# A change to a kernel

A Trainium2 kernel in raw Bass. Each change is traced through the code before it is run; then its result is given, and at the end why.

## The inputs

From the reference program:

~~~python
kernel_name = 'mk_xattn_ffn_d4_seqx_r4_5e1ba7'
~~~

The reference program's inputs, by name, type and shape:

~~~text
x: float32 [4, 1024, 256]
ctx_1024: float32 [4, 64, 256]
mask_BxSxS2_fk0: float32 [4, 1024, 64]
L0_ffn_centroids: float32 [8, 256]
L0_ffn_ln_g: float32 [256]
L0_ffn_ln_b: float32 [256]
L0_ffn_w1: float32 [8, 256, 1024]
L0_ffn_b1: float32 [8, 1024]
L0_ffn_w2: float32 [8, 1024, 256]
L0_ffn_b2: float32 [8, 256]
L1_xattn_Wq: float32 [256, 256]
L1_xattn_bq: float32 [256]
L1_xattn_Wk: float32 [256, 256]
L1_xattn_bk: float32 [256]
L1_xattn_Wv: float32 [256, 256]
L1_xattn_bv: float32 [256]
L1_xattn_Wo: float32 [256, 256]
L1_xattn_bo: float32 [256]
L1_ffn_Wr: float32 [256, 8]
L1_ffn_W1: float32 [8, 256, 1024]
L1_ffn_W2: float32 [8, 1024, 256]
L2_xattn_qkv_w: float32 [768, 256]
L2_xattn_qkv_b: float32 [768]
L2_xattn_sa_out_w: float32 [256, 256]
L2_xattn_sa_out_b: float32 [256]
L2_xattn_in_proj_w: float32 [768, 256]
L2_xattn_in_proj_b: float32 [768]
L2_xattn_mha_out_w: float32 [256, 256]
L2_xattn_mha_out_b: float32 [256]
L2_xattn_lin1_w: float32 [1024, 256]
L2_xattn_lin1_b: float32 [1024]
L2_xattn_lin2_w: float32 [256, 1024]
L2_xattn_lin2_b: float32 [256]
L2_xattn_ln1_g: float32 [256]
L2_xattn_ln1_b: float32 [256]
L2_xattn_ln2_g: float32 [256]
L2_xattn_ln2_b: float32 [256]
L2_xattn_ln3_g: float32 [256]
L2_xattn_ln3_b: float32 [256]
L2_ffn_weight: float32 [256, 256]
L2_ffn_gamma: float32 [256]
L2_ffn_beta: float32 [256]
L3_xattn_Wq: float32 [256, 256]
L3_xattn_bq: float32 [256]
L3_xattn_Wk: float32 [256, 256]
L3_xattn_bk: float32 [256]
L3_xattn_Wv: float32 [256, 256]
L3_xattn_bv: float32 [256]
L3_xattn_Wo: float32 [256, 256]
L3_xattn_bo: float32 [256]
L3_ffn_enc_W: float32 [256, 512]
L3_ffn_enc_b: float32 [512]
L3_ffn_s2c_W: float32 [512, 64]
L3_ffn_s2c_b: float32 [64]
L3_ffn_rW1: float32 [64, 64]
L3_ffn_rb1: float32 [64]
L3_ffn_rW2: float32 [64, 8]
L3_ffn_rb2: float32 [8]
L3_ffn_We1: float32 [8, 64, 256]
L3_ffn_be1: float32 [8, 256]
L3_ffn_We2: float32 [8, 256, 64]
L3_ffn_be2: float32 [8, 64]
L3_ffn_c2s_W: float32 [64, 512]
L3_ffn_c2s_b: float32 [512]
L3_ffn_dec_W: float32 [512, 256]
L3_ffn_dec_b: float32 [256]
L3_ffn_ln_g: float32 [256]
L3_ffn_ln_b: float32 [256]
~~~

## The kernel

This version passes the check below. Parts that the changes do not touch are left out, as marked.

~~~python
import numpy as np
import concourse.bass as bass
from concourse import mybir
from contextlib import ExitStack
FP32 = mybir.dt.float32
BF16 = mybir.dt.bfloat16
I32 = mybir.dt.int32
U32 = mybir.dt.uint32
ALU = mybir.AluOpType
ACT = mybir.ActivationFunctionType
AX = mybir.AxisListType.X
P = 128
B, S, D, KEYS = 4, 1024, 256, 64
T = B * S
TILES = T // P
TPB = S // P
DC = D // P
EXPERTS, F = 8, 1024
FC = F // P
LN_EPS = 1e-5
# ... lines 21 to 26 left out
def over_tiles(eng, body, lag, tiles=TILES):
    for u in range((tiles + lag + 1) // 2):
        body(u)
def wait_apart(nc, dve, sem, value, spare):
    at_least(dve, sem, value)
    if not isinstance(value, int):
        nc.vector.memset(spare, 0.0)
def at_least(eng, sem, value):
    if not (isinstance(value, int) and value <= 0):
        eng.wait_ge(sem, value)
def cols(t, w=D):
    return bass.ds(t * w, w)
def offsets(table):
    at, out = 0, {}
    for name, width in table:
        out[name] = (at, width)
        at += width
    return out, at
# ... lines 45 to 54 left out
ROWS = [(n, D) for n in ("ln_g0", "ln_b0", "bv1", "bo1", "bos2", "g1", "b1", "bv2", "bo2", "g2", "b2", "lin2_b",
# ... lines 56 to 64 left out
class Norm:
    def __init__(self, k, sb, sem, name):
        self.nc, self.neghalf, self.eps, self.spare = k.nc, k.neghalf, k.eps, k.spare
        self.st, self.mv, self.rstd = sb(name + "_st", [P, 12]), sb(name + "_mv", [P, 4]), sb(name + "_rstd", [P, 2])
        self.stats_done = sem(name + "_stats_done")
        self.rstd_done = sem(name + "_rstd_done")
        self.done = sem(name + "_done")
    def stats(self, dve, src, t, q):
        self.nc.vector.bn_stats(self.st[:, 6 * q:6 * q + 6], src).then_inc(self.stats_done, 1)
        wait_apart(self.nc, dve, self.stats_done, t * 2 + 1, self.spare)
        self.nc.vector.bn_aggr(self.mv[:, 2 * q:2 * q + 2], self.st[:, 6 * q:6 * q + 6]).then_inc(self.stats_done, 1)
    def power(self, pool, t, q):
        pool.wait_ge(self.stats_done, t * 2 + 2)
# ... lines 78 to 81 left out
        self.nc.gpsimd.tensor_tensor(self.rstd[:, q:q + 1], self.rstd[:, q:q + 1], self.neghalf,
                                     ALU.pow).then_inc(self.rstd_done, 1)
    def apply(self, dve, out, src, t, q):
        dve.wait_ge(self.rstd_done, t * 2 + 2)
        self.nc.vector.tensor_scalar(out, src, self.mv[:, 2 * q:2 * q + 1], self.rstd[:, q:q + 1],
                                     ALU.subtract, ALU.mult).then_inc(self.done, 1)
class Flip:
    def __init__(self, k, sem, name, bank):
        self.nc, self.ident, self.bank = k.nc, k.ident, bank
        self.turned, self.copied = sem(name + "_turned"), sem(name + "_copied")
    def turn(self, pe, src, t, pieces=DC):
        at_least(pe, self.copied, t)
        for c in range(pieces):
            last = self.nc.tensor.transpose(self.bank[:, c * P:(c + 1) * P], src(c), self.ident)
        last.then_inc(self.turned, 1)
    def copy(self, act, dst, t, pieces=DC):
        act.wait_ge(self.turned, t + 1)
        self.nc.scalar.activation(dst, self.bank[:, 0:pieces * P], ACT.Copy).then_inc(self.copied, 1)
def stage_tools(ctx, k, name):
    used = []
    def sb(n, shape, dtype=FP32):
        return ctx.enter_context(k.nc.sbuf_tensor(f"{name}_{n}", shape, dtype))
    def sem(n):
        used.append(k.nc.alloc_semaphore(f"{name}_{n}"))
        return used[-1]
    def clear():
        k.nc.clear_and_free_semaphores(used)
        k.nc.all_engine_barrier(sem_only=True)
    ctx.callback(clear)
    return sb, sem
# ... lines 112 to 117 stand in the diff
            if (at := lagged(u, par, lag, tiles)) is not None:
                step(*at)
GROUP = 256
GROUP0, GROUP1 = GROUP, 128
SORTED = T + (EXPERTS - 1) * GROUP1
def context_attention(k, rows, scores):
    nc, x, ps = k.nc, k.x, k.ps
    with ExitStack() as ctx:
        sb, sem = stage_tools(ctx, k, "ca")
        ln = Norm(k, sb, sem, "ln")
        h, hT = sb("h", [P, 2 * D]), sb("hT", [P, 2 * D])
# ... lines 129 to 132 left out
        flip = Flip(k, sem, "h", ps[0])
# ... lines 134 to 147 left out
        gain, shift = part_of(ROWS, k.rows, "ln_g0"), part_of(ROWS, k.rows, "ln_b0")
        centroids = k.part("centroids").rearrange("p (c e) -> p c e", c=DC)
        by_expert = scores[:, :].rearrange("p (e t) -> p e t", t=TILES)
        outer, inner = Norm(k, sb, sem, "outer"), Norm(k, sb, sem, "inner")
        n, nT = sb("n", [P, 2 * D]), sb("nT", [P, 2 * D])
        nflip = Flip(k, sem, "n", ps[1])
        rows_loaded = sem("rows_loaded")
        x_added = sem("x_added")
        affine = sem("affine")
# ... lines 157 to 160 left out
        with nc.Block() as block:
# ... lines 162 to 188 left out
            def _(pool):
# ... lines 190 to 199 left out
                def scale(t, q, _):
# ... lines 201 to 214 left out
            def _(dve):
# ... lines 216 to 219 left out
                def stats(t, q, _):
                    dve.wait_ge(tiles_loaded, t + 1)
                    ln.stats(dve, x[:, cols(t)], t, q)
                def apply(t, q, _):
                    at_least(dve, flip.turned, t - 1)
                    ln.apply(dve, h[:, q * D:(q + 1) * D], x[:, cols(t)], t, q)
# ... lines 226 to 247 left out
                def outer_stats(t, q, _):
                    wait_apart(nc, dve, x_done, t + 1, k.spare)
                    outer.stats(dve, x[:, cols(t)], t, q)
                def outer_apply(t, q, _):
                    outer.apply(dve, rows[:, cols(t)], x[:, cols(t)], t, q)
                    wait_apart(nc, dve, outer.done, t + 1, k.spare)
                    inner.stats(dve, rows[:, cols(t)], t, q)
                def inner_apply(t, q, _):
                    dve.wait_ge(x_added, t + 1)
                    at_least(dve, affine, t * 2 - 2)
                    at_least(dve, nflip.turned, t - 1)
                    at_least(dve, kept, t - 1)
                    inner.apply(dve, n[:, q * D:(q + 1) * D], rows[:, cols(t)], t, q)
# ... lines 261 to 325 left out
def flat(steps, tiles=TILES):
    for at in range(tiles + max(lag for lag, _ in steps)):
        for lag, step in steps:
            if 0 <= at - lag < tiles:
                step(at - lag, (at - lag) % 2, 0)
def head_attention(k, name, heads, table, buf, bq, bk, bv, bo, src, normalised, causal=False, loads=(), ahead=None, arrive=None):
    nc, ps, ident = k.nc, k.ps, k.ident
# ... lines 333 to 337 left out
    WIDE = heads * KEYS
    HALVES = WIDE // 512
    W = R + 2
    part = lambda n: part_of(table, buf, n).rearrange("p (c o) -> p c o", c=DC)
# ... lines 342 to 347 left out
    with ExitStack() as ctx:
        sb, sem = stage_tools(ctx, k, name)
# ... lines 350 to 355 left out
        hT, qT = sb("hT", [P, 2 * D]), sb("qT", [P, 2 * D])
# ... lines 357 to 360 left out
        ln = Norm(k, sb, sem, "ln") if normalised else None
        p_bank, hq_bank, mix_bank, o_bank = ps[G], ps[G + 1], ps[G + 2], ps[G + 3]
        flip, oflip = Flip(k, sem, "h", hq_bank), Flip(k, sem, "o", o_bank)
# ... lines 364 to 369 left out
        shifted = sem("shifted")
# ... lines 371 to 373 left out
        scaled = sem("scaled")
        projected = sem("projected")
        biased = sem("biased")
        added = sem("added")
        more_loaded = sem("more_loaded")
# ... lines 379 to 383 left out
        TURN = FIRST + (5 if ahead else 2)
        SCORE, MIX, OUT = TURN + 1, TURN + 2, TURN + 3
        KV = DC + 1 + B * DC + B + B + 1
        diagonal = ahead(k, sb, sem, src) if ahead else None
        arrival = arrive(k, sb, sem, src) if arrive else None
        with nc.Block() as block:
# ... lines 390 to 396 stand in the diff
                    arrival.load(sp)
            @block.tensor
            def _(pe):
                for m in range(DC):
                    for c in range(DC):
# ... lines 402 to 412 left out
                def turn_h(t, q, _):
                    at_least(pe, q_set, t * 2)
                    if normalised:
                        pe.wait_ge(ln.done, t + 1)
                        flip.turn(pe, lambda c: h[:, q * D + c * P:q * D + (c + 1) * P], t)
                    else:
                        pe.wait_ge(diagonal.affine, t * 2 + 2)
                        flip.turn(pe, lambda c: src[:, t * D + c * P:t * D + (c + 1) * P], t)
                def project_q(t, q, _):
                    pe.wait_ge(flip.copied, t + 1)
# ... lines 423 to 438 left out
                def turn_p(i):
                    def turn(t, q, _):
                        pe.wait_ge(exped, t + 1)
                        at_least(pe, p_copied, t * HALVES + i)
                        for j in range(4):
                            at = q * WIDE + i * 512 + j * P
                            last = nc.tensor.transpose(p_bank[:, j * P:(j + 1) * P], p[:, at:at + P], ident)
                        last.then_inc(p_turned, 1)
# ... lines 447 to 474 left out
            def _(pool):
                def power(t, q, _):
                    ln.power(pool, t, q)
# ... lines 478 to 543 left out
                def stats(t, q, _):
                    if arrival:
                        dve.wait_ge(arrival.added, t + 1)
                    ln.stats(dve, src[:, cols(t)], t, q)
                def apply(t, q, _):
                    at_least(dve, flip.turned, t - 1)
                    ln.apply(dve, h[:, q * D:(q + 1) * D], src[:, cols(t)], t, q)
# ... lines 551 to 576 left out
                    def copy(t, q, _):
                        act.wait_ge(p_turned, t * HALVES + i + 1)
                        at_least(act, mixed, t - 1)
                        at = q * WIDE + i * 512
                        nc.scalar.activation(pT[:, at:at + 512], p_bank[:, :], ACT.Copy).then_inc(p_copied, 1)
# ... lines 582 to 592 left out
def assigned_experts(k, scores):
    nc, ps, ident = k.nc, k.ps, k.ident
    NIB, ROUNDS = 15, 8
    SHARE = T // EXPERTS
    A = SHARE // P
    LO, HI = 32, 16
# ... lines 599 to 601 left out
        sb, sem = stage_tools(ctx, k, "ae")
# ... lines 603 to 609 left out
        equal, before = sb("equal", [P, TILES + 1], BF16), sb("before", [P, TILES + 1], BF16)
# ... lines 611 to 614 left out
        iota_i, iota, row_i, row = sb("iota_i", [P, LO], I32), sb("iota", [P, LO]), sb("row_i", [P, 1], I32), sb("row", [P, 1])
# ... lines 616 to 624 left out
        hid, res = sb("hid", [P, FC * SHARE]), sb("res", [P, A * D])
        b2 = sb("b2", [P, 2 * D])
# ... lines 627 to 635 left out
        turned, copied = sem("turned"), sem("copied")
        hid_made, hid_set = sem("hid_made"), sem("hid_set")
        res_made, res_copied, res_set = sem("res_made"), sem("res_copied"), sem("res_set")
# ... lines 639 to 808 left out
                def copy(e, c):
                    act.wait_ge(turned, e * DC + c + 1)
                    at_least(act, hid_made, e * FC)
                    nc.scalar.activation(rowsT[:, c * SHARE:(c + 1) * SHARE], turn_bank[:, :], ACT.Copy).then_inc(copied, 1)
# ... lines 813 to 841 left out
                def sums(e, r):
                    pe.wait_ge(counted, e * ROUNDS + r + 1)
                    nc.tensor.matmul(count_bank[:, 0:NIB], ones16[:, :], count[:, :], start=True, stop=True).then_inc(summed, 1)
# ... lines 845 to 933 left out
def place(k, rows, name, padded):
    nc, ps = k.nc, k.ps
    NG = SORTED // GROUP1
    HALF = (NG + 1) // 2
    with ExitStack() as ctx:
        sb, sem = stage_tools(ctx, k, name)
        PAD = TILES // 2
        bufs = [sb(f"scan{i}", [P, EXPERTS * (PAD + TILES)]) for i in range(2)]
        before, spread = sb("before", [P, EXPERTS * TILES]), sb("spread", [P, EXPERTS * TILES])
        totals, posf, base = sb("totals", [P, EXPERTS]), sb("posf", [P, TILES]), sb("base", [P, EXPERTS])
        size, sizei, at_or_past = sb("size", [P, EXPERTS]), sb("sizei", [P, EXPERTS], I32), sb("past", [P, 2 * HALF * 7])
        earlier = sb("earlier", [P, EXPERTS])
# ... lines 946 to 1007 left out
def expert_ffn(k, name, w1, w2, func, GROUP, tiles, sub, sets, biased):
    nc, ps, ident = k.nc, k.ps, k.ident
    A = GROUP // P
# ... lines 1011 to 1013 left out
        sb, sem = stage_tools(ctx, k, name)
        w1s, w2s = sb("w1", [P, sets * DC * F]), sb("w2", [P, sets * FC * D])
        rows, rowsT = sb("rows", [P, 2 * A * D]), sb("rowsT", [P, 2 * DC * GROUP])
        hid, res = sb("hid", [P, FC * GROUP]), sb("res", [P, 2 * A * D])
        b2 = sb("b2", [P, sets * D]) if biased else None
        b1, eb1, b1_set = sb("b1", [P, FC]), k.part("eb1"), sem("b1_set")
# ... lines 1020 to 1022 left out
        turned, copied = sem("turned"), sem("copied")
        hid_made, hid_set = sem("hid_made"), sem("hid_set")
        res_made, res_set = sem("res_made"), sem("res_set")
# ... lines 1026 to 1098 left out
                def copy(t, q, g, pair, gp, r):
                    act.wait_ge(turned, t + 1)
                    at_least(act, hid_made, (t - 1) * BLOCKS)
                    nc.scalar.activation(rowsT[:, q * DC * GROUP:(q + 1) * DC * GROUP], ps[0][:, 0:DC * GROUP],
                                         ACT.Copy).then_inc(copied, 1)
# ... lines 1104 to 1145 left out
    RING = 8
    with ExitStack() as ctx:
        sb, sem = stage_tools(ctx, k, name)
        got = sb("got", [P, RING * D])
        arrived = [sem(f"arrived{i}") for i in range(RING)]
        added = sem("added")
# ... lines 1152 to 1179 left out
def layer0(k):
    with ExitStack() as ctx:
        scores = ctx.enter_context(k.nc.sbuf_tensor("scores0", [P, EXPERTS * TILES], FP32))
        with ExitStack() as inner:
            rows = inner.enter_context(k.nc.sbuf_tensor("rows0", [P, TILES * D], FP32))
# ... lines 1185 to 1187 left out
    RING = 4
# ... lines 1189 to 1192 left out
        self.added = sem("results_added")
# ... lines 1194 to 1206 left out
    nc, x, ps = k.nc, k.x, k.ps
# ... lines 1208 to 1210 left out
        sb, sem = stage_tools(ctx, k, "r1")
        ln = Norm(k, sb, sem, "ln")
        h, hT = sb("h", [P, 2 * D]), sb("hT", [P, 2 * D])
        logits, best = sb("logits", [P, TILES * EXPERTS]), sb("best", [P, TILES * 8])
        same, seen, lead = sb("same", [P, EXPERTS * TILES]), sb("seen", [P, TILES]), sb("lead", [P, TILES])
        flip = Flip(k, sem, "h", ps[0])
# ... lines 1217 to 1221 left out
                def stats(t, q, _):
                    ln.stats(dve, x[:, cols(t)], t, q)
                def apply(t, q, _):
                    at_least(dve, flip.turned, t - 1)
                    at_least(dve, kept, t - 1)
                    ln.apply(dve, h[:, q * D:(q + 1) * D], x[:, cols(t)], t, q)
# ... lines 1228 to 1256 left out
                def copy(t, q, _):
                    at_least(act, scored, t - 1)
                    flip.copy(act, hT[:, q * D:(q + 1) * D], t)
# ... lines 1260 to 1268 left out
                def turn(t, q, _):
                    pe.wait_ge(ln.done, t + 1)
                    flip.turn(pe, lambda c: h[:, q * D + c * P:q * D + (c + 1) * P], t)
# ... lines 1272 to 1279 left out
def layer1_ffn(k):
    with ExitStack() as ctx:
        rows = ctx.enter_context(k.nc.sbuf_tensor("rows1", [P, TILES * D], FP32))
# ... lines 1283 to 1286 left out
class DiagonalAttention:
    def __init__(self, k, sb, sem, y):
        self.k, self.nc, self.y = k, k.nc, y
        part = lambda n: part_of(SEC2, k.sec2, n).rearrange("p (c o) -> p c o", c=DC)
        self.row = lambda n: part_of(ROWS, k.rows, n)
        self.vs, self.os = part("vs"), part("os")
        self.pre, self.post = Norm(k, sb, sem, "pre"), Norm(k, sb, sem, "post")
        self.h, self.hT, self.hb = sb("dh", [P, 2 * D]), sb("dhT", [P, 2 * D]), sb("dhb", [P, 2 * D])
# ... lines 1295 to 1297 left out
        self.flip = Flip(k, sem, "dh", self.turn_bank)
        self.folded, self.fold_copied, self.bias_set = sem("folded"), sem("fold_copied"), sem("bias_set")
        self.projected = sem("d_projected")
        self.biased, self.added = sem("d_biased"), sem("d_added")
        self.affine = sem("affine")
# ... lines 1303 to 1330 left out
    def stats(self, dve):
        return lambda t, q, _: self.pre.stats(dve, self.k.x[:, cols(t)], t, q)
    def pre_power(self, pool):
        return lambda t, q, _: self.pre.power(pool, t, q)
    def apply(self, dve):
        def step(t, q, _):
            at_least(dve, self.flip.turned, t - 1)
            at_least(dve, self.biased, t - 1)
            self.pre.apply(dve, self.h[:, q * D:(q + 1) * D], self.k.x[:, cols(t)], t, q)
        return step
    def bias(self, pool):
# ... lines 1342 to 1350 left out
    def turn(self, pe):
        def step(t, q, _):
            pe.wait_ge(self.pre.done, t + 1)
            self.flip.turn(pe, lambda c: self.h[:, q * D + c * P:q * D + (c + 1) * P], t)
        return step
    def copy(self, act):
        def step(t, q, _):
            at_least(act, self.projected, t - 1)
            self.flip.copy(act, self.hT[:, q * D:(q + 1) * D], t)
        return step
    def project(self, pe):
        def step(t, q, _):
            pe.wait_ge(self.flip.copied, t + 1)
# ... lines 1364 to 1367 left out
            last.then_inc(self.projected, 1)
        return step
    def add(self, dve):
        def step(t, q, _):
            dve.wait_ge(self.projected, t + 1)
            dve.wait_ge(self.biased, t + 1)
            self.nc.vector.tensor_tensor(self.y[:, cols(t)], self.out_bank, self.hb[:, q * D:(q + 1) * D],
                                         ALU.add).then_inc(self.added, 1)
            dve.wait_ge(self.added, t + 1)
            self.post.stats(dve, self.y[:, cols(t)], t, q)
        return step
    def post_power(self, pool):
        return lambda t, q, _: self.post.power(pool, t, q)
    def post_apply(self, dve):
        def step(t, q, _):
            at_least(dve, self.affine, t * 2 - 2)
            self.post.apply(dve, self.z[:, q * D:(q + 1) * D], self.y[:, cols(t)], t, q)
        return step
    def scale(self, pool):
        def step(t, q, _):
            part = self.z[:, q * D:(q + 1) * D]
            pool.wait_ge(self.post.done, t + 1)
            self.nc.gpsimd.tensor_tensor(part, part, self.row("g1"), ALU.mult).then_inc(self.affine, 1)
            pool.wait_ge(self.affine, t * 2 + 1)
            self.nc.gpsimd.tensor_tensor(self.y[:, cols(t)], part, self.row("b1"), ALU.add).then_inc(self.affine, 1)
        return step
def feed_forward(k, y, peak):
    nc, x, ps = k.nc, k.x, k.ps
    row = lambda n: part_of(ROWS, k.rows, n)
# ... lines 1397 to 1532 stand in the diff
    absw, keep, sign = sb("absw", [P, DC * D]), sb("keep", [P, DC * D]), sb("sign", [P, DC * D])
    sums, delta = sb("sums", [P, 2]), sb("delta", [P, 1])
    chain, asked, given = sem("chain"), sem("asked"), sem("given")
    def vector(dve):
        done = [0]
        def step(ins):
            done[0] += 1
            ins.then_inc(chain, 1)
            dve.wait_ge(chain, done[0])
        step(nc.vector.tensor_scalar(absw[:, :], w, -1.0, None, ALU.mult))
        step(nc.vector.tensor_tensor(absw[:, :], absw[:, :], w, ALU.max))
        nc.vector.tensor_reduce(sums[:, 0:1], absw[:, :], AX, ALU.add).then_inc(asked, 1)
        dve.wait_ge(given, 1)
        step(nc.vector.tensor_scalar(delta[:, :], ps[0][:, 0:1], 1.0 / (D * D), 0.7, ALU.mult, ALU.mult))
        step(nc.vector.tensor_scalar(keep[:, :], absw[:, :], delta[:, :], None, ALU.is_gt))
        step(nc.vector.tensor_tensor(absw[:, :], absw[:, :], keep[:, :], ALU.mult))
        step(nc.vector.tensor_reduce(sums[:, 0:1], absw[:, :], AX, ALU.add))
        nc.vector.tensor_reduce(sums[:, 1:2], keep[:, :], AX, ALU.add).then_inc(asked, 1)
        step(nc.vector.tensor_scalar(sign[:, :], w, 0.0, None, ALU.is_gt))
        step(nc.vector.tensor_scalar(absw[:, :], w, 0.0, None, ALU.is_lt))
        step(nc.vector.tensor_tensor(sign[:, :], sign[:, :], absw[:, :], ALU.subtract))
# ... lines 1554 to 1558 left out
    def tensor(pe):
        pe.wait_ge(asked, 1)
        nc.tensor.matmul(ps[0][:, 0:1], k.ones[:, :], sums[:, 0:1], start=True, stop=True).then_inc(given, 1)
        pe.wait_ge(asked, 2)
        nc.tensor.matmul(ps[0][:, 0:2], k.ones[:, :], sums[:, :], start=True, stop=True).then_inc(given, 1)
    return vector, tensor
def quantised_product(k, n_all, peak):
    nc, x, ps = k.nc, k.x, k.ps
    MAGIC = 1.5 * 2 ** 23
    QMAX = 127.0
    with ExitStack() as ctx:
        sb, sem = stage_tools(ctx, k, "qp")
        top, topT, scale = sb("top", [P, P]), sb("topT", [P, 1]), sb("scale", [P, 1])
# ... lines 1572 to 1574 left out
        with nc.Block() as block:
            @block.vector
            def _(dve):
                done = [0]
# ... lines 1579 to 1596 left out
        turned, copied, made, added = sem("turned"), sem("copied"), sem("made"), sem("added")
        turned_bank = ps[0][:, 0:P].bitcast(BF16)
        with nc.Block() as block:
            @block.vector
            def _(dve):
                def quantise(t, q, _):
                    part = n[:, q * D:(q + 1) * D]
                    at_least(dve, rounded, t * 3 - 3)
                    nc.vector.tensor_scalar(part, n_all[:, cols(t)], inv[:, :], MAGIC, ALU.mult, ALU.add).then_inc(rounded, 1)
# ... lines 1606 to 1610 left out
                def add(t, q, _):
                    dve.wait_ge(made, t + 1)
                    nc.vector.scalar_tensor_tensor(x[:, cols(t)], ps[1 + q][:, 0:D], out_scale[:, :], x[:, cols(t)],
                                                   ALU.mult, ALU.add).then_inc(added, 1)
                over_tiles(dve, lambda u: run_lagged(u, [(2, add), (0, quantise)]), 2)
            @block.scalar
            def _(act):
                def copy(t, q, _):
                    act.wait_ge(turned, t + 1)
                    at_least(act, made, t - 1)
                    nc.scalar.activation(wholeT[:, q * D:(q + 1) * D], turned_bank, ACT.Copy).then_inc(copied, 1)
                over_tiles(act, lambda u: run_lagged(u, [(0, copy)]), 0)
            @block.tensor
            def _(pe):
                def turn(t, q, _):
                    pe.wait_ge(rounded, t * 3 + 3)
                    at_least(pe, copied, t)
                    for c in range(DC):
                        last = nc.tensor.transpose(turned_bank[:, c * P:(c + 1) * P],
                                                   whole[:, q * D + c * P:q * D + (c + 1) * P], k.ident16[:, :])
                    last.then_inc(turned, 1)
                def product(t, q, _):
                    pe.wait_ge(copied, t + 1)
                    at_least(pe, added, t - 1)
                    for c in range(DC):
                        last = nc.tensor.matmul(ps[1 + q][:, 0:D], wholeT[:, q * D + c * P:q * D + (c + 1) * P],
                                                k.tern[:, c * D:(c + 1) * D], start=(c == 0), stop=(c == DC - 1))
                    last.then_inc(made, 1)
                over_tiles(pe, lambda u: run_lagged(u, [(0, turn), (0, product)]), 0)
def layer2(k):
# ... lines 1641 to 1647 stand in the diff
def gated_experts(k):
    nc, x, ps, ident = k.nc, k.x, k.ps, k.ident
    part3 = lambda n, c: part_of(SEC3, k.secA, n).rearrange("p (c o) -> p c o", c=c)
    part65 = lambda n: part_of(SEC65, k.sec65, n)
    row = lambda n: part_of(ROWS, k.rows, n)
# ... lines 1653 to 1655 left out
    at65, _ = offsets(SEC65)
    M, H, HC, E = 64, 512, 4, EXPERTS
    N, WIDE = 4, 4 * P
    STEPS = TILES // N
    PAIRS = E // 2
    with ExitStack() as ctx:
        sb, sem = stage_tools(ctx, k, "ge")
        st, mv, rstd = sb("st", [P, 6 * N]), sb("mv", [P, 2 * N]), sb("rstd", [P, N])
        post_st, post_mv, post_rstd = sb("post_st", [P, 6 * N]), sb("post_mv", [P, 2 * N]), sb("post_rstd", [P, N])
        h, hT = sb("h", [P, N * D]), sb("hT", [P, DC * WIDE])
        encT, contT, routeT = sb("encT", [P, HC * WIDE]), sb("contT", [P, WIDE]), sb("routeT", [M + 1, WIDE])
# ... lines 1667 to 1669 left out
        hid = k.sec2[:, 0:8 * WIDE]
# ... lines 1671 to 1681 left out
        turned, copied = sem("turned"), sem("copied")
# ... lines 1683 to 1686 left out
        gating, ranking, z_set, z_sig, gate_set = [sem(n) for n in ("gating", "ranking", "z_set", "z_sig", "gate_set")]
        gate_turned, gate_copied, gate_stored, gate_spread = [sem(n) for n in ("gate_turned", "gate_copied", "gate_stored",
                                                                             "gate_spread")]
        hid_made, even_set, odd_set = sem("hid_made"), sem("even_set"), sem("odd_set")
# ... lines 1691 to 1693 left out
        post_stats, post_rstd_set, post_applied = sem("post_stats"), sem("post_rstd_set"), sem("post_applied")
# ... lines 1695 to 1705 left out
        with nc.Block() as block:
# ... lines 1707 to 1734 left out
            def _(pe):
# ... lines 1736 to 1749 left out
                def turn(s, c):
# ... lines 1751 to 1855 left out
                def copy(s, c):
                    act.wait_ge(turned, s * DC + c + 1)
                    at_least(act, enc_made, s * HC)
                    nc.scalar.activation(hT[:, c * WIDE:(c + 1) * WIDE], side[:, :], ACT.Copy).then_inc(copied, 1)
# ... lines 1860 to 1934 left out
                def stats(s):
                    for i in range(N):
                        nc.vector.bn_stats(st[:, 6 * i:6 * i + 6], x[:, cols(tile(s, i))]).then_inc(pre_stats, 1)
                    at_least(dve, pre_rstd, s * 2)
                    for i in range(N):
                        dve.wait_ge(pre_stats, s * 2 * N + i + 1)
                        nc.vector.bn_aggr(mv[:, 2 * i:2 * i + 2], st[:, 6 * i:6 * i + 6]).then_inc(pre_stats, 1)
                def apply(s):
                    dve.wait_ge(pre_rstd, s * 2 + 2)
                    dve.wait_ge(pre_stats, (s + 1) * 2 * N)
                    at_least(dve, turned, s * DC)
                    for i in range(N):
                        nc.vector.tensor_scalar(h[:, i * D:(i + 1) * D], x[:, cols(tile(s, i))], mv[:, 2 * i:2 * i + 1],
                                                rstd[:, i:i + 1], ALU.subtract, ALU.mult).then_inc(applied, 1)
# ... lines 1949 to 2042 left out
            def _(pool):
                def power(s):
                    pool.wait_ge(pre_stats, (s + 1) * 2 * N)
                    at_least(pool, applied, s * N)
                    nc.gpsimd.tensor_tensor(rstd[:, :], mv[:, :].rearrange("p (i v) -> p i v", v=2)[:, :, 1],
                                            k.eps.to_broadcast([P, N]), ALU.add).then_inc(pre_rstd, 1)
                    pool.wait_ge(pre_rstd, s * 2 + 1)
                    nc.gpsimd.tensor_tensor(rstd[:, :], rstd[:, :], k.neghalf.to_broadcast([P, N]), ALU.pow).then_inc(pre_rstd, 1)
# ... lines 2051 to 2058 left out
                def finish(s):
                    for i in range(N):
# ... lines 2061 to 2065 left out
                        nc.gpsimd.tensor_tensor(part, part, row("ln_b3"), ALU.add).then_inc(finished, 1)
# ... lines 2067 to 2088 left out
def stages(k):
    layer0(k)
    head_attention(k, "h1", 16, SEC1, k.secA, "bq1", "bk1", "bv1", "bo1", k.x, True, causal=True, arrive=ArrivingResults)
# ... lines 2092 to 2094 left out
def build(nc, args, out):
    k = Kit()
    k.nc = nc
    (k.d_x, k.d_mask, k.d_sec0, k.d_sec1, k.d_sec2, k.d_sec3, k.d_sec65, k.d_rows,
# ... lines 2099 to 2103 left out
    with ExitStack() as ctx:
        sb = lambda n, s, d=FP32: ctx.enter_context(nc.sbuf_tensor(n, s, d))
        k.x = sb("x", [P, TILES * D])
        k.sec0 = sb("sec0", [P, offsets(SEC0)[1]])
        k.secA = sb("secA", [P, offsets(SEC3)[1]])
        k.sec2 = sb("sec2", [P, offsets(SEC2)[1]])
        k.sec65 = sb("sec65", [65, offsets(SEC65)[1]])
        k.rows = sb("rows", [P, offsets(ROWS)[1]])
# ... lines 2112 to 2117 stand in the diff
        k.gate1 = sb("gate1", [P, TILES])
        k.tern, k.alpha = sb("tern", [P, DC * D], BF16), sb("alpha", [P, 1])
        k.packs = [(SEC0, k.sec0)]
        k.ident = k.part("ident")
        k.psum = ctx.enter_context(nc.psum_tensor("banks", [P, 8 * 512], FP32))
        k.ps = [k.psum[:, i * 512:(i + 1) * 512] for i in range(8)]
# ... lines 2124 to 2126 left out
def kernel(**inputs):
# ... lines 2128 to 2144 left out
    sec0 = dict(
        ident=np.eye(P, dtype=f32), tri=(p[:, None] < p[None, :]).astype(f32),
# ... lines 2147 to 2163 left out
    sec2 = dict(vs=kmajor(qkv_w[2 * D:].T), os=kmajor(i["L2_xattn_sa_out_w"].T), wq=kmajor(inw[:D].T),
                wk=kmajor(inw[D:2 * D].T), wv=kmajor(inw[2 * D:].T), wo=kmajor(i["L2_xattn_mha_out_w"].T),
                lin1=kmajor(i["L2_xattn_lin1_w"].T), lin2=kmajor(i["L2_xattn_lin2_w"].T),
# ... lines 2167 to 2175 left out
    rows = dict(ln_g0=i["L0_ffn_ln_g"], ln_b0=i["L0_ffn_ln_b"], bv1=i["L1_xattn_bv"], bo1=i["L1_xattn_bo"],
                bos2=i["L2_xattn_sa_out_b"], g1=i["L2_xattn_ln1_g"], b1=i["L2_xattn_ln1_b"], bv2=inb[2 * D:],
                bo2=i["L2_xattn_mha_out_b"], g2=i["L2_xattn_ln2_g"], b2=i["L2_xattn_ln2_b"],
                lin2_b=i["L2_xattn_lin2_b"], g3=i["L2_xattn_ln3_g"], b3=i["L2_xattn_ln3_b"],
                gamma=i["L2_ffn_gamma"], beta=i["L2_ffn_beta"], bv3=i["L3_xattn_bv"], bo3=i["L3_xattn_bo"],
# ... lines 2181 to 2194 left out
~~~

## The check

Each version is built for the chip and then run in the instruction-level simulator with its race detector on. The run must end, and the outputs must be finite and agree with the reference within bounds. A version can fail by a data race, a semaphore race, a deadlock, NaN or inf, wrong values, a read of memory that it has not written, or a refusal by the build. The simulator fills memory that was never written with NaN and refuses most reads of bytes that still belong to an earlier tile.

## Change 1, to the kernel above

~~~diff
--- before.py
+++ after.py
@@ -112,6 +112,9 @@
 def part_of(table, buf, name):
     at, _ = offsets(table)
     return buf[:, at[name][0]:at[name][0] + at[name][1]]
+def columns_of(k, name):
+    at = offsets(ROWS)[0][name][0]
+    return k.d_rows[at:at + 2 * D].rearrange("(j p) -> p j", p=P)
 def run_lagged(u, steps, tiles=TILES):
     for par in range(2):
         for lag, step in steps:
@@ -390,7 +393,8 @@
             @block.sync
             def _(sp):
                 for to, of in loads:
-                    sp.dma_start(to, of).then_inc(more_loaded, 16)
+                    with nc.allow_non_contiguous_dma(reason="vectors of 256, one number a partition"):
+                        sp.dma_start(to, of).then_inc(more_loaded, 16)
                 if loads:
                     sp.wait_ge(more_loaded, 16 * len(loads))
                 if arrival:
@@ -1397,136 +1401,204 @@
     lin1 = part_of(SEC2, k.sec2, "lin1").rearrange("p (c f) -> p c f", c=DC)
     lin2 = part_of(SEC2, k.sec2, "lin2").rearrange("p (f d) -> p f d", f=FC)
     b1 = k.part("lin1_b")
-    HALF = FC // 2
+    N, RING = 4, 4
+    STEPS = TILES // N
+    WIDE = N * P
+    AHEAD = 6
     with ExitStack() as ctx:
         sb, sem = stage_tools(ctx, k, "ff")
-        pre, post = Norm(k, sb, sem, "pre"), Norm(k, sb, sem, "post")
-        h, hT, hid = sb("h", [P, 2 * D]), sb("hT", [P, 2 * D]), sb("hid", [P, 2 * F])
-        z = sb("z", [P, 2 * D])
-        flip = Flip(k, sem, "h", ps[0])
-        affine = sem("affine")
-        biased = sem("biased")
-        hid_made = sem("hid_made")
-        act_set, dve_set = sem("act_set"), sem("dve_set")
-        projected, added = sem("projected"), sem("added")
-        affine3 = sem("affine3")
-        x_added = sem("x_added")
-        outer, inner, n = Norm(k, sb, sem, "outer"), Norm(k, sb, sem, "inner"), sb("n", [P, 2 * D])
-        affine_n = sem("affine_n")
-        peaked = sem("peaked")
+        hT = k.sec2[:, 0:2 * DC * WIDE]
+        z = k.sec2[:, 2 * DC * WIDE:2 * DC * WIDE + RING * D]
+        hid = sb("hid", [P, FC * WIDE])
+        w, v = sb("w", [P, 2 * D]), sb("v", [P, 2 * D])
+        after = sb("after", [P, D])
+        st, mv = sb("st", [P, 12]), sb("mv", [P, 2 * RING])
+        post_st, post_mv = sb("post_st", [P, 12]), sb("post_mv", [P, 2 * RING])
+        sum_st, sum_mv = sb("sum_st", [P, 12]), sb("sum_mv", [P, 2 * RING])
+        rstd, offset = sb("rstd", [P, RING]), sb("offset", [P, RING])
+        post_rstd, sum_rstd = sb("post_rstd", [P, RING]), sb("sum_rstd", [P, RING])
+        after_set = sem("after_set")
+        stats_done, factors, factor_set = sem("stats_done"), sem("factors"), sem("factor_set")
+        z_set, scaled = sem("z_set"), sem("scaled")
+        turned, copied = sem("turned"), sem("copied")
+        hid_made, hid_set, hid_used = sem("hid_made"), sem("hid_set"), sem("hid_used")
+        res_made, added = sem("res_made"), sem("added")
+        post_stats, post_factors, post_set = sem("post_stats"), sem("post_factors"), sem("post_set")
+        shifted, gained, x_set = sem("shifted"), sem("gained"), sem("x_set")
+        sum_stats, sum_factors, sum_set = sem("sum_stats"), sem("sum_factors"), sem("sum_set")
+        gained_n, n_set, peaked = sem("gained_n"), sem("n_set"), sem("peaked")
+        gain2, shift2 = k.affine2[:, 0:DC], k.affine2[:, DC:2 * DC]
+        one = lambda a, t: a[:, t % RING:t % RING + 1]
+        mean = lambda a, t: a[:, t % RING * 2:t % RING * 2 + 1]
+        var = lambda a, t: a[:, t % RING * 2 + 1:t % RING * 2 + 2]
+        both = lambda a, t: a[:, t % RING * 2:t % RING * 2 + 2]
+        of_ring = lambda a, t: a[:, t % RING * D:(t % RING + 1) * D]
+        def result_bank(s, a):
+            return ps[4 + a][:, 0:D] if s == STEPS - 1 else ps[4 + 2 * (s % 2) + a // 2][:, a % 2 * D:(a % 2 + 1) * D]
         with nc.Block() as block:
             @block.vector
             def _(dve):
+                nc.vector.tensor_tensor(after[:, :], row("b2"), row("lin2_b"), ALU.add).then_inc(after_set, 1)
                 def stats(t, q, _):
-                    pre.stats(dve, y[:, cols(t)], t, q)
-                def apply(t, q, _):
-                    at_least(dve, flip.turned, t - 1)
-                    at_least(dve, biased, t - 1)
-                    pre.apply(dve, h[:, q * D:(q + 1) * D], y[:, cols(t)], t, q)
-                def hidden(t, q, _):
-                    dve.wait_ge(hid_made, t * 2 + 2)
-                    at_least(dve, projected, t - 1)
-                    for j in range(HALF):
-                        f = HALF + j
-                        last = nc.vector.tensor_scalar(hid[:, q * F + f * P:q * F + (f + 1) * P], ps[2][:, j * P:(j + 1) * P],
-                                                       b1[:, f:f + 1], 0.0, ALU.add, ALU.max)
-                    last.then_inc(dve_set, 1)
+                    nc.vector.bn_stats(st[:, 6 * q:6 * q + 6], y[:, cols(t)]).then_inc(stats_done, 1)
+                    dve.wait_ge(stats_done, t * 2 + 1)
+                    at_least(dve, factor_set, t - RING + 1)
+                    nc.vector.bn_aggr(both(mv, t), st[:, 6 * q:6 * q + 6]).then_inc(stats_done, 1)
                 def add(t, q, _):
-                    dve.wait_ge(projected, t + 1)
-                    dve.wait_ge(biased, t + 1)
-                    nc.vector.tensor_tensor(y[:, cols(t)], ps[3 + q][:, 0:D], y[:, cols(t)], ALU.add).then_inc(added, 1)
-                    wait_apart(nc, dve, added, t + 1, k.spare)
-                    post.stats(dve, y[:, cols(t)], t, q)
-                def apply_post(t, q, _):
-                    at_least(dve, x_added, t - 1)
-                    post.apply(dve, z[:, q * D:(q + 1) * D], y[:, cols(t)], t, q)
-                def bias(t, q, _):
-                    dve.wait_ge(affine, t * 2 + 2)
-                    nc.vector.tensor_tensor(y[:, cols(t)], h[:, q * D:(q + 1) * D], row("lin2_b"), ALU.add)\
-                        .then_inc(biased, 1)
-                def add_x(t, q, _):
-                    dve.wait_ge(affine3, t * 2 + 2)
-                    nc.vector.tensor_tensor(x[:, cols(t)], z[:, q * D:(q + 1) * D], x[:, cols(t)], ALU.add)\
-                        .then_inc(x_added, 1)
-                def outer_stats(t, q, _):
-                    wait_apart(nc, dve, x_added, t + 1, k.spare)
-                    outer.stats(dve, x[:, cols(t)], t, q)
-                def outer_apply(t, q, _):
-                    outer.apply(dve, y[:, cols(t)], x[:, cols(t)], t, q)
-                    wait_apart(nc, dve, outer.done, t + 1, k.spare)
-                    inner.stats(dve, y[:, cols(t)], t, q)
-                def inner_apply(t, q, _):
-                    at_least(dve, affine_n, t * 2 - 2)
-                    inner.apply(dve, n[:, q * D:(q + 1) * D], y[:, cols(t)], t, q)
-                def peak_of(t, q, _):
-                    dve.wait_ge(affine_n, t * 2 + 2)
-                    nc.vector.tensor_reduce(peak[:, bass.ds(t, 1)], y[:, cols(t)], AX, ALU.max,
+                    dve.wait_ge(res_made, t + 1 if t // N == STEPS - 1 else t // 2 * 2 + 2)
+                    dve.wait_ge(scaled, t * 2 + 2)
+                    nc.vector.tensor_tensor(y[:, cols(t)], result_bank(t // N, t % N), y[:, cols(t)], ALU.add).then_inc(added, 1)
+                    dve.wait_ge(added, t + 1)
+                    nc.vector.bn_stats(post_st[:, 6 * q:6 * q + 6], y[:, cols(t)]).then_inc(post_stats, 1)
+                    dve.wait_ge(post_stats, t * 2 + 1)
+                    nc.vector.bn_aggr(both(post_mv, t), post_st[:, 6 * q:6 * q + 6]).then_inc(post_stats, 1)
+                def add_norm(t, q, _):
+                    part = w[:, q * D:(q + 1) * D]
+                    dve.wait_ge(post_stats, t * 2 + 2)
+                    at_least(dve, x_set, t - 1)
+                    nc.vector.scalar_tensor_tensor(part, y[:, cols(t)], mean(post_mv, t), row("g3"), ALU.subtract,
+                                                   ALU.mult).then_inc(gained, 1)
+                    dve.wait_ge(gained, t + 1)
+                    dve.wait_ge(post_set, t + 1)
+                    dve.wait_ge(shifted, t + 1)
+                    nc.vector.scalar_tensor_tensor(x[:, cols(t)], part, one(post_rstd, t), x[:, cols(t)], ALU.mult,
+                                                   ALU.add).then_inc(x_set, 1)
+                    dve.wait_ge(x_set, t + 1)
+                    nc.vector.bn_stats(sum_st[:, 6 * q:6 * q + 6], x[:, cols(t)]).then_inc(sum_stats, 1)
+                    dve.wait_ge(sum_stats, t * 2 + 1)
+                    nc.vector.bn_aggr(both(sum_mv, t), sum_st[:, 6 * q:6 * q + 6]).then_inc(sum_stats, 1)
+                def norm_of_norm(t, q, _):
+                    part = v[:, q * D:(q + 1) * D]
+                    dve.wait_ge(sum_stats, t * 2 + 2)
+                    at_least(dve, n_set, t - 1)
+                    nc.vector.scalar_tensor_tensor(part, x[:, cols(t)], mean(sum_mv, t), row("gamma"), ALU.subtract,
+                                                   ALU.mult).then_inc(gained_n, 1)
+                    dve.wait_ge(gained_n, t + 1)
+                    dve.wait_ge(sum_set, t + 1)
+                    nc.vector.scalar_tensor_tensor(y[:, cols(t)], part, one(sum_rstd, t), row("beta"), ALU.mult,
+                                                   ALU.add).then_inc(n_set, 1)
+                    dve.wait_ge(n_set, t + 1)
+                    nc.vector.tensor_reduce(peak[:, t:t + 1], y[:, cols(t)], AX, ALU.max,
                                             apply_absolute_value=True).then_inc(peaked, 1)
-                over_tiles(dve, lambda u: run_lagged(u, [(1, apply), (0, stats), (5, apply_post), (9, inner_apply),
-                                                         (2, hidden), (2, bias), (7, outer_apply), (6, add_x),
-                                                         (6, outer_stats), (10, peak_of), (3, add)]), 10)
+                flat([(AHEAD + 5, add_norm), (AHEAD + 4, add), (0, stats), (AHEAD + 6, norm_of_norm)])
             @block.gpsimd
             def _(pool):
+                def find_factor(t, q, _):
+                    to = one(rstd, t)
+                    pool.wait_ge(stats_done, t * 2 + 2)
+                    at_least(pool, z_set, t - RING + 1)
+                    nc.gpsimd.tensor_tensor(to, var(mv, t), k.eps, ALU.add).then_inc(factors, 1)
+                    pool.wait_ge(factors, t * 2 + 1)
+                    nc.gpsimd.tensor_tensor(to, to, k.neghalf, ALU.pow).then_inc(factors, 1)
+                    pool.wait_ge(factors, t * 2 + 2)
+                    nc.gpsimd.tensor_scalar(one(offset, t), to, mean(mv, t), -1.0, ALU.mult, ALU.mult).then_inc(factor_set, 1)
                 def scale(t, q, _):
-                    part = h[:, q * D:(q + 1) * D]
-                    pool.wait_ge(pre.done, t + 1)
-                    nc.gpsimd.tensor_tensor(part, part, row("g2"), ALU.mult).then_inc(affine, 1)
-                    pool.wait_ge(affine, t * 2 + 1)
-                    nc.gpsimd.tensor_tensor(part, part, row("b2"), ALU.add).then_inc(affine, 1)
-                def finish(t, q, _):
-                    part = z[:, q * D:(q + 1) * D]
-                    pool.wait_ge(post.done, t + 1)
-                    nc.gpsimd.tensor_tensor(part, part, row("g3"), ALU.mult).then_inc(affine3, 1)
-                    pool.wait_ge(affine3, t * 2 + 1)
-                    nc.gpsimd.tensor_tensor(part, part, row("b3"), ALU.add).then_inc(affine3, 1)
-                def affine_of(t, q, _):
-                    part = n[:, q * D:(q + 1) * D]
-                    pool.wait_ge(inner.done, t + 1)
-                    nc.gpsimd.tensor_tensor(part, part, row("gamma"), ALU.mult).then_inc(affine_n, 1)
-                    pool.wait_ge(affine_n, t * 2 + 1)
-                    nc.gpsimd.tensor_tensor(y[:, cols(t)], part, row("beta"), ALU.add).then_inc(affine_n, 1)
-                over_tiles(pool, lambda u: run_lagged(u, [(1, scale), (0, lambda t, q, _: pre.power(pool, t, q)),
-                                                          (5, finish), (4, lambda t, q, _: post.power(pool, t, q)),
-                                                          (8, lambda t, q, _: inner.power(pool, t, q)), (9, affine_of),
-                                                          (6, lambda t, q, _: outer.power(pool, t, q))]), 9)
+                    if t == 0:
+                        pool.wait_ge(after_set, 1)
+                    pool.wait_ge(z_set, t + 1)
+                    nc.gpsimd.tensor_tensor(y[:, cols(t)], of_ring(z, t), row("g2"), ALU.mult).then_inc(scaled, 1)
+                    pool.wait_ge(scaled, t * 2 + 1)
+                    nc.gpsimd.tensor_tensor(y[:, cols(t)], y[:, cols(t)], after[:, :], ALU.add).then_inc(scaled, 1)
+                def shift(t, q, _):
+                    nc.gpsimd.tensor_tensor(x[:, cols(t)], x[:, cols(t)], row("b3"), ALU.add).then_inc(shifted, 1)
+                def find_post_factor(t, q, _):
+                    to = one(post_rstd, t)
+                    pool.wait_ge(post_stats, t * 2 + 2)
+                    at_least(pool, x_set, t - RING + 1)
+                    nc.gpsimd.tensor_tensor(to, var(post_mv, t), k.eps, ALU.add).then_inc(post_factors, 1)
+                    pool.wait_ge(post_factors, t + 1)
+                    nc.gpsimd.tensor_tensor(to, to, k.neghalf, ALU.pow).then_inc(post_set, 1)
+                def find_sum_factor(t, q, _):
+                    to = one(sum_rstd, t)
+                    pool.wait_ge(sum_stats, t * 2 + 2)
+                    at_least(pool, n_set, t - RING + 1)
+                    nc.gpsimd.tensor_scalar(to, var(sum_mv, t), 1.0 + LN_EPS, LN_EPS ** 2, ALU.mult, ALU.add).then_inc(sum_factors, 1)
+                    pool.wait_ge(sum_factors, t + 1)
+                    nc.gpsimd.tensor_tensor(to, to, k.neghalf, ALU.pow).then_inc(sum_set, 1)
+                flat([(AHEAD + 4, find_post_factor), (0, find_factor), (AHEAD + 5, find_sum_factor), (1, scale), (AHEAD, shift)])
             @block.scalar
             def _(act):
-                def copy(t, q, _):
-                    at_least(act, hid_made, t * 2 - 2)
-                    flip.copy(act, hT[:, q * D:(q + 1) * D], t)
-                def hidden(t, q, _):
-                    act.wait_ge(hid_made, t * 2 + 1)
-                    at_least(act, projected, t - 1)
-                    for f in range(HALF):
-                        last = nc.scalar.activation(hid[:, q * F + f * P:q * F + (f + 1) * P], ps[1][:, f * P:(f + 1) * P],
-                                                    ACT.Relu, bias=b1[:, f:f + 1])
-                    last.then_inc(act_set, 1)
-                over_tiles(act, lambda u: run_lagged(u, [(1, copy), (2, hidden)]), 2)
+                def normalise(t):
+                    act.wait_ge(factor_set, t + 1)
+                    at_least(act, turned, t - RING + 1)
+                    at_least(act, scaled, (t - RING + 1) * 2)
+                    nc.scalar.activation(of_ring(z, t), y[:, cols(t)], ACT.Identity, scale=one(rstd, t),
+                                         bias=one(offset, t)).then_inc(z_set, 1)
+                def copy(t):
+                    s, a = t // N, t % N
+                    act.wait_ge(turned, t + 1)
+                    at_least(act, hid_made, (s - 1) * FC)
+                    for c in range(DC):
+                        at = (s % 2 * DC + c) * WIDE + a * P
+                        nc.scalar.activation(hT[:, at:at + P], ps[0][:, c * P:(c + 1) * P], ACT.Identity, scale=gain2[:, c:c + 1],
+                                             bias=shift2[:, c:c + 1]).then_inc(copied, 1)
+                def hidden(s, f):
+                    act.wait_ge(hid_made, s * FC + f + 1)
+                    if f < FC - 1:
+                        at_least(act, hid_used, (s - 1) * (FC - 1) + f + 1)
+                    else:
+                        at_least(act, res_made, s * N)
+                    nc.scalar.activation(hid[:, f * WIDE:(f + 1) * WIDE], ps[1 + f % 3][:, :], ACT.Relu,
+                                         bias=b1[:, f:f + 1]).then_inc(hid_set, 1)
+                for at in range(1 - AHEAD, TILES):
+                    s, i = at // N, at % N
+                    if at >= 0:
+                        hidden(s, 2 * i)
+                    if 0 <= at + AHEAD - 1 < TILES:
+                        normalise(at + AHEAD - 1)
+                    if at >= 0:
+                        hidden(s, 2 * i + 1)
+                    if 0 <= at + AHEAD - 2 < TILES:
+                        copy(at + AHEAD - 2)
             @block.tensor
             def _(pe):
-                def turn(t, q, _):
-                    pe.wait_ge(affine, t * 2 + 2)
-                    flip.turn(pe, lambda c: h[:, q * D + c * P:q * D + (c + 1) * P], t)
-                def hidden(t, q, _):
-                    pe.wait_ge(flip.copied, t + 1)
-                    for half, read in ((0, act_set), (1, dve_set)):
-                        at_least(pe, read, t)
-                        for j in range(HALF):
-                            f = half * HALF + j
-                            for c in range(DC):
-                                last = nc.tensor.matmul(ps[1 + half][:, j * P:(j + 1) * P], lin1[:, c, f * P:(f + 1) * P],
-                                                        hT[:, q * D + c * P:q * D + (c + 1) * P],
-                                                        start=(c == 0), stop=(c == DC - 1))
-                        last.then_inc(hid_made, 1)
-                def project(t, q, _):
-                    at_least(pe, added, t - 1)
+                def turn(t):
+                    pe.wait_ge(z_set, t + 1)
+                    at_least(pe, copied, t * DC)
+                    for c in range(DC):
+                        last = nc.tensor.transpose(ps[0][:, c * P:(c + 1) * P], of_ring(z, t)[:, c * P:(c + 1) * P], k.ident)
+                    last.then_inc(turned, 1)
+                def hidden(s, f):
+                    if f == 0:
+                        pe.wait_ge(copied, (s + 1) * N * DC)
+                    at_least(pe, hid_set, s * FC + f - 2 if f > 2 else s * FC)
+                    for c in range(DC):
+                        at = (s % 2 * DC + c) * WIDE
+                        last = nc.tensor.matmul(ps[1 + f % 3][:, :], lin1[:, c, f * P:(f + 1) * P], hT[:, at:at + WIDE],
+                                                start=(c == 0), stop=(c == DC - 1))
+                    last.then_inc(hid_made, 1)
+                def sums(s, f):
+                    pe.wait_ge(hid_set, s * FC + f + 1)
+                    if f == 0:
+                        at_least(pe, added, (s - 1) * N)
+                    for a in range(N):
+                        last = nc.tensor.matmul(result_bank(s, a), hid[:, f * WIDE + a * P:f * WIDE + (a + 1) * P], lin2[:, f, :],
+                                                start=(f == 0 and a % 2 == 0), stop=(f == FC - 1), skip_group_check=True)
+                        if f == FC - 1:
+                            last.then_inc(res_made, 1)
+                    if f < FC - 1:
+                        last.then_inc(hid_used, 1)
+                for t in range(N):
+                    turn(t)
+                for s in range(STEPS - 1):
+                    hidden(s, 0)
+                    hidden(s, 1)
                     for f in range(FC):
-                        if f % HALF == 0:
-                            pe.wait_ge((act_set, dve_set)[f // HALF], t + 1)
-                        last = nc.tensor.matmul(ps[3 + q][:, 0:D], hid[:, q * F + f * P:q * F + (f + 1) * P], lin2[:, f, :],
+                        sums(s, f)
+                        if f + 2 < FC:
+                            hidden(s, f + 2)
+                        if f % 2 == 0:
+                            turn((s + 1) * N + f // 2)
+                s = STEPS - 1
+                for f in range(FC):
+                    hidden(s, f)
+                pe.wait_ge(hid_set, STEPS * FC)
+                pe.wait_ge(added, s * N)
+                for a in range(N):
+                    for f in range(FC):
+                        last = nc.tensor.matmul(result_bank(s, a), hid[:, f * WIDE + a * P:f * WIDE + (a + 1) * P], lin2[:, f, :],
                                                 start=(f == 0), stop=(f == FC - 1))
-                    last.then_inc(projected, 1)
-                over_tiles(pe, lambda u: run_lagged(u, [(2, hidden), (1, turn), (3, project)]), 3)
+                    last.then_inc(res_made, 1)
 def ternary_weights(k, sb, sem):
     nc, ps = k.nc, k.ps
     w = part_of(SEC2, k.sec2, "tern")
@@ -1641,7 +1713,7 @@
     with ExitStack() as ctx:
         y = ctx.enter_context(k.nc.sbuf_tensor("y2", [P, TILES * D], FP32))
         head_attention(k, "h2", 8, SEC2, k.sec2, "bq2", "bk2", "bv2", "bo2", y, False,
-                       ahead=DiagonalAttention, loads=[(k.secA[:, :], k.d_sec3)])
+                       ahead=DiagonalAttention, loads=[(k.secA[:, :], k.d_sec3), (k.affine2[:, :], columns_of(k, "g2"))])
         peak = ctx.enter_context(k.nc.sbuf_tensor("peak", [P, TILES], FP32))
         feed_forward(k, y, peak)
         quantised_product(k, y, peak)
@@ -2112,6 +2184,7 @@
         k.neghalf, k.eps, k.spare = [sb(n, [P, 1])[:, 0:1] for n in ("neghalf", "eps", "spare")]
         k.ones = sb("ones", [P, P])
         k.ident16 = sb("ident16", [P, P], BF16)
+        k.affine2 = sb("affine2", [P, 2 * DC])
         k.pos = sb("pos", [P, TILES], I32)
         k.tile_expert = sb("tile_expert", [P, 40], I32)
         k.onehot = sb("onehot", [P, EXPERTS * TILES])
~~~

### Trace

1. The hunks, in order.
 - New `columns_of`: reads 2*D values of `k.d_rows` as `[P, 4]`.
 - `block.sync` in `head_attention`: every `loads` DMA now sits under `allow_non_contiguous_dma`, and the count on `more_loaded` follows `len(loads)`.
 - `feed_forward`, rewritten: hT and z move into `k.sec2`; rings of 4; step width N=4, WIDE=512, STEPS=8; banks 0, 1-3 and 4-7; about 25 semaphores.
 - `layer2`: a second load, into `k.affine2`.
 - `build`: `affine2` `[P, 4]`.

2. Affine columns. ROWS lists `"g2", "b2"` side by side, so 512 values starting at g2 give columns 0-1 = g2 and 2-3 = b2. This matches `k.affine2[:, 0:DC]` and `[:, DC:2 * DC]`. Two DMAs raise `more_loaded` to 32, and sp waits for 32. Readers come in a later block. The slice needs a one-dimensional `d_rows`; its shape is in left-out lines.

3. Does `k.sec2[:, 0:3072]` still hold anything live? hT takes 0:2048 and z takes 2048:3072. The sec2 dict starts vs 512, os 512, then wq, wk, wv, wo of 1024 each, so lin1 would start at 5120 and tern presumably lies beyond. vs..wo serve only the finished attention. The SEC2 table itself is left out; the dict order supports the reading.

4. z ring. `normalise(4)` rewrites slot 0 after `turned >= 1` and `scaled >= 2`, so the transpose and `scale(0)` have both read it. `normalise(31)` needs turned 28 and scaled 56. Pool writes y(t) only after `z_set >= t+1`, past both ACT's read and, through `factor_set`, bn_stats.

5. Factor rings. `stats(t)` rewrites mv after `factor_set >= t-3`, whose last increment follows the offset's read of the mean. rstd and offset are rewritten after `z_set >= t-3`. post_rstd waits x_set t-3, sum_rstd n_set t-3. post_mv slot t is rewritten by `add(t)` at position t+10; `add_norm(t-4)` ran at t+7, waited on post_set (Pool's var read) and on gained (its own mean read). sum_mv is covered likewise by sum_set and gained_n. The two-slot st buffers: the wait 2(t-1)+1 during tile t-1 covers aggr t-2, increment 2t-2. w and v wait x_set and n_set at t-1. All close.

6. Bank 0. `turn(t)` waits `copied >= 2t`, `copy(t)` waits `turned >= t+1`: strict alternation. hT half s%2 is rewritten after `hid_made >= (s-1)*8`, so step s-2 has been consumed. PE `hidden(s,0)` waits `copied >= (s+1)*8`; at s=7 that is 64 = 32 tiles x 2.

7. Banks 1-3. f=3 reuses bank 1 and waits hid_set s*8+1, the read of f=0. f=7 uses bank 2 and waits s*8+5, the read of f=4. f=0..2 wait or follow s*8. hid block f is rewritten after `hid_used >= (s-1)*7+f+1`; at s=7, f=6 that is 49 = 7*7 increments. f=7 waits `res_made >= 28`. Exact.

8. Result banks. Steps 0..6 use 4,5 or 6,7, two tiles a bank. Does the odd tile lose its sum? At f=0 the even tile has start=True and clears the whole bank's bits; the odd tile then has start=False on clear bits and overwrites. From f=1 both accumulate with no further clear. The PSUM page of the Trainium skill allows just this idiom for disjoint columns. `add(t)` waits `t // 2 * 2 + 2`, so no read meets a write in its bank. `sums(s,0)` waits added (s-1)*4, which frees the banks of s-2. In step 7 banks 4..7 hold one tile each, after added 28; `add(28)` reads bank 4 while PE writes bank 5, separate banks.

9. Deadlock, first trips. ACT starts at -5 with normalise(0); by at=-1 normalise(4) and copy(3) are issued, needing turned 4 and scaled 2. PE then runs hidden(0,0), hidden(0,1), sums(0,0), hidden(0,2), turn(4); turn(4) needs z_set 5 and copied 8, both present. copy(4) in at=0 follows hidden(0,1) and gets turned 5. Vector meets add(0) at position 10 with stats 0..9 done; step 0's results need hidden(0,7), behind normalise(8), which needs factor 8 (Pool position 8) and scaled 10 (Pool position 5). No cycle.

10. Middle trip. normalise(4s+8) in at=4s+3 needs Pool position 4s+8, behind post factor 4s-2, behind add(4s-2), from step s-1, whose sums precede step s on PE. sums(s,0) needs add(4s-5), Vector position 4s+5; add_norm(4s-6) before it needs Pool to have passed scale(4s+2), hence normalise(4s+2) at ACT position 4s-3, after hidden(s-1,2), already fed. PE turns 4 + 7*4 = 32.

11. Vector against Pool. norm_of_norm(t) at t+12 needs find_sum_factor(t) at Pool t+11, which needs add_norm(t) at Vector t+11, which needs post factor t at Pool t+10, which needs add(t) at Vector t+10. The chain descends. In Vector t+11 add_norm(t) precedes add(t+1), so Pool's post factor of t+1 is served. shift(t) ran at t+6, before its reader.

12. x and y. shift writes x with no wait, but no earlier access to x exists in the block; add_norm waits shifted t+1, then x_set before bn_stats. y(t) is overwritten by norm_of_norm after its last reader completed through gained. `after` is guarded by after_set at Pool t=0.

13. Arithmetic. Double normalisation: with var v the product is 1/sqrt(v(v+eps)/(v+eps)+eps(v+eps)) = 1/sqrt(v(1+eps)+eps^2). In that last form, it matches `1.0 + LN_EPS, LN_EPS ** 2`. The residual is z*g2 + (b2+lin2_b), as before; ACT gives lin1 the input z*g2+b2. (y-mean)*g3*rstd + (x+b3) is the old sum regrouped.

14. Legality and space. `[P,1]` scale and bias operands are allowed on ScalarE. Pool touches SBUF only. Each DVE instruction has at most one PSUM input. Stage buffers go from about 4096 columns to about 5376, some 5 KiB more; the full total cannot be formed because the tables are left out. Semaphores stay near the old number.

15. Weighing. No ordering fault is found. The riskiest new access is the shared result bank, closed by `start=(f == 0 and a % 2 == 0)` and the wait `t // 2 * 2 + 2`. What remains open is the shape of `d_rows`, SEC2's order and space. The forecast is a pass.

Verdict before the run: it passes the check (chance of passing: 82 in 100).

### Result

The version passed the check. It also gave the right result on a Trainium2 chip.

## Why change 1 passed

A near version failed with a data race:

~~~text
PsumBankConflict: PSUM bank conflict (core 0): DVE READ(banks) and the earlier PE WRITE(banks) both use PSUM bank 4, partitions 0-31, and nothing orders them: the earlier instruction is PE instruction #4273 and engine DVE is only synchronized with PE instructions through #4272.
Prior Instruction I-19327 :  PE Matmult out=[dt.float32@banks_set+2304:[[4096, 128], [1, 256]]] in=[dt.float32@sec2_set+6912:[[7680, 128], [1, 256]], dt.float32@ff_hid_set+3712:[[4096, 128], [1, 128]]] start_tensor_calc=False stop_tensor_calc=True tile_size=(128, 128) tile_position=(0, 0)  update:S[ff_res_made]++1
[cut]
~~~

From that version to this one:

~~~diff
--- before.py
+++ after.py
@@ -1446,5 +1446,5 @@
                     nc.vector.bn_aggr(both(mv, t), st[:, 6 * q:6 * q + 6]).then_inc(stats_done, 1)
                 def add(t, q, _):
-                    dve.wait_ge(res_made, t + 1)
+                    dve.wait_ge(res_made, t + 1 if t // N == STEPS - 1 else t // 2 * 2 + 2)
                     dve.wait_ge(scaled, t * 2 + 2)
                     nc.vector.tensor_tensor(y[:, cols(t)], result_bank(t // N, t % N), y[:, cols(t)], ALU.add).then_inc(added, 1)
~~~

The riskiest place is the shared result bank. In steps 0 to 6, `ps[4 + 2 * (s % 2) + a // 2]` puts two tiles in one bank. On the last block PE raises `res_made` once per tile: `if f == FC - 1: last.then_inc(res_made, 1)`.

The near version let `add` pass at `t + 1`. For an even tile the vector engine could then read its half while PE was still writing the odd tile's half. The message shows this. The write at `banks+2304` is bank 4, column 256. The `hid` offset 3712 is 7*512+128, so f = 7 and a = 1. DVE is synchronized only through PE #4272, and the writer is #4273. The tile index of the read is not printed; it is likely the even tile of that pair.

The passing line waits `t // 2 * 2 + 2`, so both tiles of the pair are finished. In the last step each tile has its own bank, and `t + 1` is enough. In the other direction, `at_least(pe, added, (s - 1) * N)` holds PE back until step s-2 has been read.

The rule is that two engines must not touch one bank and quadrant at once, even at different columns. It comes from the PSUM page of the Trainium skill, and the message agrees.

The trace in hindsight. The forecast was right. Step 8 decided it: it quoted the pair wait and said why no read meets a write in that bank.

Step 3 is false in "wq, wk, wv, wo of 1024 each, so lin1 would start at 5120". `kmajor(inw[:D].T)` is 256 by 256, so 512 columns each. Six parts fill 0:3072, and `lin1` starts at 3072, exactly where `z` ends, by the dict's order. The message agrees: `sec2+6912` at f = 7 puts `lin2` at 6912 - 7*256 = 5120. So z has no slack before `lin1`, though the conclusion holds.

The other counts stand on recounting, among them 49, 28, 64 and the growth of about 5 KiB.

Steps 2, 3 and 14 leaned on left-out lines for the shape of `d_rows`, the order of `SEC2` and the space total. The pass settles that the build accepts them and the values agree.

To carry over. When a change packs two tiles into one PSUM bank, check that each read waits for the last write to the whole bank and not only to its own columns, and that the next start in that bank waits for both reads.
